# A change to a kernel

A Trainium2 kernel in raw Bass. Each change is traced through the code before it is run; then its result is given, and at the end why.

## The inputs

The reference program's inputs, by name, type and shape:

~~~text
x: float32 [8, 128, 128]
cond_1024: float32 [8, 128]
ctx_1024: float32 [8, 120, 128]
L0_xcond_w_ada: float32 [128, 1152]
L0_xcond_b_ada: float32 [1152]
L0_xcond_w_qkv: float32 [128, 384]
L0_xcond_b_qkv: float32 [384]
L0_xcond_w_so: float32 [128, 128]
L0_xcond_b_so: float32 [128]
L0_xcond_w_q: float32 [128, 128]
L0_xcond_b_q: float32 [128]
L0_xcond_w_kv: float32 [128, 256]
L0_xcond_b_kv: float32 [256]
L0_xcond_w_co: float32 [128, 128]
L0_xcond_b_co: float32 [128]
L0_xcond_w_m1: float32 [128, 1024]
L0_xcond_b_m1: float32 [1024]
L0_xcond_w_m2: float32 [512, 128]
L0_xcond_b_m2: float32 [128]
L1_xcond_W_mod: float32 [128, 768]
L1_xcond_b_mod: float32 [768]
L1_xcond_W_qkv: float32 [128, 384]
L1_xcond_b_qkv: float32 [384]
L1_xcond_W_proj: float32 [128, 128]
L1_xcond_b_proj: float32 [128]
L1_xcond_W_qc: float32 [128, 128]
L1_xcond_b_qc: float32 [128]
L1_xcond_W_kvc: float32 [128, 256]
L1_xcond_b_kvc: float32 [256]
L1_xcond_W_cproj: float32 [128, 128]
L1_xcond_b_cproj: float32 [128]
L1_xcond_W_mlp1: float32 [128, 512]
L1_xcond_b_mlp1: float32 [512]
L1_xcond_W_mlp2: float32 [512, 128]
L1_xcond_b_mlp2: float32 [128]
L2_xcond_Wq: float32 [128, 128]
L2_xcond_bq: float32 [128]
L2_xcond_Wkv: float32 [128, 256]
L2_xcond_bkv: float32 [256]
L2_xcond_Wp: float32 [128, 128]
L2_xcond_bp: float32 [128]
L2_xcond_Wss_q: float32 [128, 256]
L2_xcond_bss_q: float32 [256]
L2_xcond_Wss_kv: float32 [128, 256]
L2_xcond_bss_kv: float32 [256]
L3_xcond_ln1_w: float32 [256, 128]
L3_xcond_ln1_b: float32 [256]
L3_xcond_ln2_w: float32 [256, 128]
L3_xcond_ln2_b: float32 [256]
L3_xcond_ln3_w: float32 [256, 128]
L3_xcond_ln3_b: float32 [256]
L3_xcond_qkv_w: float32 [384, 128]
L3_xcond_sa_out_w: float32 [128, 128]
L3_xcond_q_w: float32 [128, 128]
L3_xcond_k_w: float32 [128, 128]
L3_xcond_v_w: float32 [128, 128]
L3_xcond_ca_out_w: float32 [128, 128]
L3_xcond_ffn_w1: float32 [512, 128]
L3_xcond_ffn_b1: float32 [512]
L3_xcond_ffn_w2: float32 [128, 512]
L3_xcond_ffn_b2: float32 [128]
~~~

## The kernel

This version passes the check below. Parts that the changes do not touch are left out, as marked.

~~~python
from contextlib import ExitStack
import numpy as np
import concourse.bass as bass
from concourse import mybir
F32 = mybir.dt.float32
BF16 = mybir.dt.bfloat16
ALU = mybir.AluOpType
ACT = mybir.ActivationFunctionType
AX = mybir.AxisListType.X
B, L, C, LC = 8, 128, 128, 120
H = 16
D = C // H
G = 4
J = H // G
SHIFT = 32
# ... lines 16 to 21 stand in the diff
NMOD = len(MODS)
NVEC = 2 * NMOD + GATED
class Blk:
    def __init__(self, kind, name, mod=None, eps=1e-6, windows=1, ctx=None, rope=False, bias=True, gate=None, act=None):
        self.kind, self.name, self.mod, self.eps, self.windows = kind, name, mod, eps, windows
        self.ctx, self.rope, self.bias, self.gate, self.act = ctx, rope, bias, gate, act
        self.attn = kind != "mlp"
        self.keys = LC if ctx is not None else L
BLOCKS = [
    Blk("soft", "sa0", mod=0, windows=2, gate=0),
    Blk("topk", "xa0", mod=1, ctx=0, gate=1),
    Blk("mlp", "ml0", mod=2, gate=2, act=ACT.Silu),
    Blk("soft", "sa1", mod=3, gate=3),
    Blk("soft", "xa1", ctx=1),
# ... lines 36 to 41 left out
NBLK = len(BLOCKS)
BIASED = [n for n, k in enumerate(BLOCKS) if k.bias and k.attn]
# ... lines 44 to 55 left out
for _k in BLOCKS:
    for _w, _n in ((("q", 1), ("k", 1), ("v", 1), ("o", 1)) if _k.attn
                   else (("b1", CH * (2 if _k.act == ACT.Silu else 1)), ("b2", 1))):
        if _k.bias:
# ... lines 60 to 68 stand in the diff
        def sem(name):
            return ctx.enter_context(nc.semaphore(name))
        def sems(name, n=G):
            return [sem(f"{name}{i}") for i in range(n)]
        bank_a = [ctx.enter_context(nc.psum_tensor(f"bank_a{i}", [128, 512], F32)) for i in range(2)]
        bank_b = [ctx.enter_context(nc.psum_tensor(f"bank_b{i}", [128, 512], F32)) for i in range(2)]
        bank_o = ctx.enter_context(nc.psum_tensor("bank_o", [128, 512], F32))
        bank_p = ctx.enter_context(nc.psum_tensor("bank_p", [128, 512], F32))
        bank_f = ctx.enter_context(nc.psum_tensor("bank_f", [128, 512], F32))
# ... lines 78 to 81 left out
        c_sb = sb("c_sb", [128, CTOT])
# ... lines 83 to 86 left out
        mods = sb("mods", [128, NVEC * B])
        bprime = sb("bprime", [128, NBLK])
        gbias = sb("gbias", [128, GATED * B])
# ... lines 90 to 96 left out
        half_neg = sb("half_neg", [128, 2 * B])
        ident = c_sb[:, 0:128]
# ... lines 99 to 106 stand in the diff
        rstd = sb("rstd", [128, 2])
        xn = [sb(f"xn{i}", [128, C]) for i in range(2)]
        ht = [sb(f"ht{i}", [128, L]) for i in range(2)]
        cslot = [sb(f"cslot{i}", [128, LC]) for i in range(2)]
# ... lines 111 to 120 stand in the diff
        mres = sb("mres", [128, H])
        mparts = sb("mparts", [128, 3 * H], BF16)
        mt = sb("mt", [128, L], BF16)
        pt = [sb(f"pt{i}", [128, 512]) for i in range(2)]
        ot = sb("ot", [128, 2 * L])
        rec = sb("rec", [128, H])
# ... lines 127 to 136 left out
        x_in, w_in, small_in, wmod_in, ctx_in = sem("x_in"), sems("w_in", 5), sem("small_in"), sem("wmod_in"), sem("ctx_in")
        silu_c, consts_made, pads_zero, pads_made = sem("silu_c"), sem("consts_made"), sem("pads_zero"), sem("pads_made")
        mods_mm, mods_add, mods_made, bp_mm, bp_made = (
            sem("mods_mm"), sem("mods_add"), sem("mods_made"), sem("bp_mm"), sem("bp_made"))
        gb_made = sem("gb_made")
        c_stat, c_aggr, c_eps, c_rstd, c_norm, c_tr, c_out = (
# ... lines 143 to 151 stand in the diff
        t8_done, tmr_done, t16_done, s3_done, mask_done, p_done = (
            sems("t8_done"), sems("tmr_done"), sems("t16_done"), sems("s3_done"), sems("mask_done"), sems("p_done"))
        b_done, pt_done, pv_done = sems("b_done"), sems("pt_done"), sems("pv_done", G - 1)
        o_done, o_free = sem("o_done"), sem("o_free")
        otn_done, rec_done, on_done, ont_done, ontc_done = (
            sem("otn_done"), sem("rec_done"), sem("on_done"), sem("ont_done"), sem("ontc_done"))
        y_done, yt_done, yb_done, xadd_done = sem("y_done"), sem("yt_done"), sem("yb_done"), sem("xadd_done")
        act_done, hid_done = sem("act_done"), sem("hid_done")
        stored = sem("stored")
        def before(n, *kinds):
# ... lines 162 to 167 stand in the diff
            return before(n, "soft")
        def topk_(n):
# ... lines 170 to 176 left out
        class At:
            def __init__(self, eng, n, c, i=None, held=None):
                self.eng, self.n, self.c, self.i, self.held = eng, n, c, i, held
                self.k, self.u = BLOCKS[n], c % 2
            def value(self, scale, add):
                if self.i is None:
                    return scale * self.c + add
                key = (scale, scale * self.c + add)
                if key not in self.held:
                    self.held[key] = self.eng.snap(self.i * (2 * scale) + key[1])
                    self.eng.compute_val(self.held[key])
                return self.held[key]
            def span(self, width, at=0):
                return bass.ds(self.value(width, at), width)
            def one(self, at):
                return bass.ds(self.value(1, at), 1)
            def wait(self, semaphore, base, back=0, carry=None):
                if self.i is None and base + self.c + 1 - back <= 0:
                    return
                value = self.value(1, base + 1 - back)
# ... lines 197 to 202 stand in the diff
        def pipeline(eng, step):
# ... lines 204 to 220 stand in the diff
        def bcol(k, what, at=0):
            c = BCOL[k.name, what] + at
            return b_sb[:, c:c + 1]
        def heads4(ap, n):
            return ap.rearrange("p (j n) -> p j n", n=n)
# ... lines 226 to 231 left out
        def _(sp):
# ... lines 233 to 236 left out
            sp.dma_start(wmod_sb[:], wmod).then_inc(wmod_in, 16)
            sp.dma_start(ctx_sb[0][:], ctx_t).then_inc(ctx_in, 16)
            sp.dma_start(ctxn_sb[:].rearrange("p (b c) -> p b c", b=B), ctx_n.rearrange("b s c -> s b c")).then_inc(ctx_in, 16)
            lo = 0
# ... lines 241 to 248 stand in the diff
        @block.gpsimd
        def _(pool):
# ... lines 251 to 256 stand in the diff
                for t in vpad:
                    last = nc.gpsimd.memset(t[:].rearrange("p (g r) -> p g r", g=G)[:, :, 64 * j + 32 + j:64 * j + 33 + j], 1.0)
# ... lines 259 to 274 left out
            def rstd_of(a):
                u = a.u
                a.wait(aggr_done, all_(a.n), carry=(pads_made, 1))
                a.wait(xn_done, all_(a.n), 2, carry=(pads_made, 1))
                nc.gpsimd.tensor_scalar(vareps[:, u:u + 1], mv[:, 2 * u + 1:2 * u + 2], a.k.eps, None, ALU.add).then_inc(eps_done, 1)
                a.wait(eps_done, all_(a.n))
                nc.gpsimd.tensor_tensor(rstd[:, u:u + 1], vareps[:, u:u + 1], half_neg[:, 0:1], ALU.pow).then_inc(rstd_done, 1)
            def context_of(a):
                if a.k.ctx is None:
                    return
                if a.k.ctx and a.first:
                    pool.wait_ge(c_out, 10)
                if a.k.ctx == 0 and a.first:
# ... lines 288 to 308 stand in the diff
                for g in range(G):
                    cols = slice(g * J * LC, (g + 1) * J * LC)
                    a.wait(s3_done[g], topk_(a.n), carry=(pads_made, 1))
                    nc.gpsimd.tensor_scalar(s3[:, cols], s3[:, cols], TAKEN, None, ALU.is_le).then_inc(mask_done[g], 1)
                    a.wait(mask_done[g], topk_(a.n))
# ... lines 314 to 329 stand in the diff
        @block.scalar
        def _(sc):
            sc.dma_start(x_sb[0:L - SHIFT, :].rearrange("p (b c) -> p b c", b=B), x[:, SHIFT:L, :].rearrange("b t c -> t b c")).then_inc(x_in, 16)
            sc.dma_start(x_sb[L - SHIFT:L, :].rearrange("p (b c) -> p b c", b=B), x[:, 0:SHIFT, :].rearrange("b t c -> t b c")).then_inc(x_in, 16)
# ... lines 334 to 349 left out
            def modulate(a):
                a.wait(xnt_done, all_(a.n))
                a.wait(proj_done, all_(a.n), 2)
                if a.k.mod is None:
                    nc.scalar.activation(ht[a.u][:], bank_p[:, 0:L], ACT.Copy).then_inc(ht_done, 1)
# ... lines 355 to 371 stand in the diff
                    for j in range(J):
                        last = nc.scalar.activation(
                            dst[rows, :].rearrange("p (g r) -> p g r", g=G)[:, :, 72 * j:72 * j + D],
                            bank_m[rows, 128:256].rearrange("p (g j d) -> p g j d", g=G, j=J)[:, :, j, :], ACT.Copy)
                last.then_inc(v_done, 1)
# ... lines 377 to 429 left out
            def heads_out(a):
# ... lines 431 to 433 left out
                nc.scalar.activation(ont[:], bank_f[:, 0:L], ACT.Copy).then_inc(ontc_done, 1)
            def branch_out(a):
                if not a.k.attn:
# ... lines 437 to 456 stand in the diff
                if done is not None:
                    branch_out(done)
                if attn:
# ... lines 460 to 465 stand in the diff
            pipeline(sc, step)
        @block.vector
        def _(ve):
# ... lines 469 to 485 left out
            for e in range(2):
                for b in range(B):
                    last = nc.vector.tensor_scalar(
                        cnorm[:, (e * B + b) * C:(e * B + b + 1) * C], ctxn_sb[:, b * C:(b + 1) * C], cmv[:, 2 * b:2 * b + 1],
# ... lines 490 to 499 stand in the diff
                nc.vector.bn_aggr(mv[:, 2 * u:2 * u + 2], stat[:, 6 * u:6 * u + 6]).then_inc(aggr_done, 1)
            def normalise(a):
                u = a.u
                a.wait(rstd_done, all_(a.n))
                a.wait(xnt_done, all_(a.n), 2)
                nc.vector.tensor_scalar(xn[u][:], x_sb[:, a.span(C)], mv[:, 2 * u:2 * u + 1], rstd[:, u:u + 1],
                                        ALU.subtract, ALU.mult).then_inc(xn_done, 1)
            def rotate(a):
                if not (a.k.attn and a.k.rope):
                    return
# ... lines 510 to 516 stand in the diff
                last.then_inc(ropec_done, 1)
                for at, m, c, s in parts:
                    last = nc.vector.tensor_tensor(ropes[:, at:at + m], bank_p[:, 256 + at:256 + at + m], c_sb[:, CCOL[s]:CCOL[s] + m], ALU.mult)
# ... lines 520 to 527 stand in the diff
                a.wait(mparts_done, soft_(a.n), 1)
                nc.vector.tensor_reduce(nmax[:, g * J:(g + 1) * J], heads4(bank_a[g % 2][:, 0:J * n], n), AX, ALU.max,
                                        negate=True).then_inc(a_free[g], 1)
            def split(a):
                base = soft_(a.n)
# ... lines 533 to 566 left out
            def row_stage(a, g):
                if a.k.kind == "soft":
                    maximum(a, g)
                elif a.k.kind == "topk":
                    take_top(a, g)
            def divide(a):
                if not a.k.attn:
                    return
                a.wait(otn_done, attn_(a.n))
# ... lines 576 to 582 stand in the diff
            def add(a):
                a.wait(yb_done, all_(a.n))
                nc.vector.tensor_tensor(x_sb[:, a.span(C)], x_sb[:, a.span(C)], bank_f[:, 0:C], ALU.add).then_inc(xadd_done, 1)
            def hidden_gate(a):
# ... lines 587 to 590 left out
                for c in range(CH):
                    last = nc.vector.scalar_tensor_tensor(
# ... lines 593 to 634 stand in the diff
            pe.wait_ge(wmod_in, 16)
            pe.wait_ge(silu_c, 1)
            for v in range(NVEC):
                m = v % NMOD if v < 2 * NMOD else v - 2 * NMOD
                src = cond_sb if MODS[m].startswith("L3") else scond_sb
                last = nc.tensor.matmul(bank_p[:, v * B:(v + 1) * B], wmod_sb[:, v * C:(v + 1) * C], src[:], start=True, stop=True)
            last.then_inc(mods_mm, 1)
            for i in range(4):
                if i % 2 == 0:
                    pe.wait_ge(c_norm, i // 2 + 1)
                bank = (bank_b[0], bank_b[1], bank_o, bank_f)[i]
                for r in range(4):
# ... lines 647 to 660 stand in the diff
                if a.first:
                    if a.n and BLOCKS[a.n - 1].attn:
                        pe.wait_ge(qk_done, attn_(a.n))
# ... lines 664 to 670 stand in the diff
                a.wait(ht_done, all_(a.n))
# ... lines 672 to 682 stand in the diff
                        pe.wait_ge(mt_done, soft_(a.n))
                elif k.kind == "soft":
                    a.wait(mt_done, soft_(a.n), 1)
                nc.tensor.matmul(bank_m[0:n, 128:256], src, w(k, "v"), start=True, stop=True).then_inc(proj_done, 1)
            def scores_by_row(a, g):
                u, k = a.u, a.k
# ... lines 689 to 703 stand in the diff
                    return
                a.wait(mparts_done, soft_(a.n), carry=(consts_made, 1))
                a.wait(v_done, attn_(a.n), carry=(consts_made, 1))
                nc.tensor.transpose(bank_m[0:3 * H, 0:L // 2].bitcast(BF16), mparts[:], identb[:]).then_inc(mpt_done, 1)
            def scores_by_key(a, g):
# ... lines 709 to 713 left out
                if k.kind == "topk":
                    a.wait(p_done[g], topk_(a.n))
                    for j in range(J):
                        h = g * J + j
                        last = nc.tensor.transpose(bank[0:LC, j * L:(j + 1) * L], pn[:, h * LC:(h + 1) * LC], ident)
                    last.then_inc(b_done[g], 1)
# ... lines 720 to 740 stand in the diff
                n = k.keys
                q = L // k.windows
                a.wait(pt_done[g], attn_(a.n))
# ... lines 744 to 754 left out
                last.then_inc(pv_done[g] if g < G - 1 else o_done, 1)
            def sums_back(a):
# ... lines 757 to 765 stand in the diff
            def heads_back(a):
                if not a.k.attn:
# ... lines 768 to 770 left out
            def project_out(a):
# ... lines 772 to 774 left out
                nc.tensor.matmul(bank_f[:, 0:L], w(a.k, "o"), ont[:], start=True, stop=True).then_inc(y_done, 1)
            def branch_back(a):
                if a.k.attn:
# ... lines 778 to 784 stand in the diff
                    return
                u, k = a.u, a.k
                a.wait(ht_done, all_(a.n))
# ... lines 788 to 799 left out
            def down(a):
# ... lines 801 to 805 left out
                src = hid[u] if k.act == ACT.Silu else act[u]
                a.wait(o_free, all_(a.n), 1)
# ... lines 808 to 827 stand in the diff
                if done is not None:
# ... lines 829 to 846 stand in the diff
                if rows:
                    scores_by_row(nxt, 2)
                    scores_by_row(nxt, 3)
# ... lines 850 to 868 stand in the diff
def kernel(**inputs):
    import concourse.bacc as bacc
    from concourse.bass_utils import run_bass_kernel_spmd
    a = {k: np.asarray(v) for k, v in inputs.items()}
    def l0(s): return a["L0_xcond_" + s]
    def l1(s): return a["L1_xcond_" + s]
    def l2(s): return a["L2_xcond_" + s]
    def l3(s): return a["L3_xcond_" + s]
    def cut(m, i): return m[..., i * C:(i + 1) * C]
# ... lines 878 to 882 left out
    wmod = np.concatenate([cut(m[0], i) for m, i in scales + shifts + gates], axis=1)
    bmod = np.stack([cut(m[1], i) for m, i in scales + shifts + gates], axis=1)
# ... lines 885 to 908 stand in the diff
    arrays = {
        "x": a["x"], "cond_t": a["cond_1024"].T, "ctx_n": ctx, "ctx_t": ctx.transpose(2, 0, 1).reshape(C, B * LC),
# ... lines 911 to 913 left out
    arrays = {f"in_{k}": np.ascontiguousarray(v) for k, v in arrays.items()}
# ... lines 915 to 920 stand in the diff
~~~

## The check

Each version is built for the chip and then run in the instruction-level simulator with its race detector on. The run must end, and the outputs must be finite and agree with the reference within bounds. A version can fail by a data race, a semaphore race, a deadlock, NaN or inf, wrong values, a read of memory that it has not written, or a refusal by the build. The simulator fills memory that was never written with NaN and refuses most reads of bytes that still belong to an earlier tile.

## Change 1, to the kernel above

~~~diff
--- before.py
+++ after.py
@@ -16,6 +16,11 @@
 HID = 512
 CH = HID // C
 SCALE = float(D) ** -0.5
+S = H // 2
+R = 2 * D
+PARTS = 3
+Q_SLOTS = [(0, 3, 1), (0, 3, 1), (0, 2, 1)]
+K_SLOTS = [(0, 1, 3), (1, 1, 3), (2, 1, 2)]
 TAKEN = -3.0e38
 MODS = ["L0a", "L0c", "L0m", "L1a", "L1m", "L2q", "L2kv", "L31", "L32", "L33"]
 GATED = 5
@@ -60,9 +65,9 @@
             BCOL[_k.name, _w] = _at
             _at += _n
 BTOT = _at
-CCOL = {"ident": 0, "headmask": 128, "sel": 132, "cos": 148, "sin": 276, "cosc": 404, "sinc": 524, "groupmask": 644}
-CTOT = CCOL["groupmask"] + G
-def build(nc, x, cond_t, ctx_n, ctx_t, wmod, bmod, wts, bias, consts, out):
+CCOL = {"ident": 0, "headmask": 128, "sel": 130, "cos": 146, "sin": 274, "cosc": 402, "sinc": 522}
+CTOT = 642
+def build(nc, x, cond_t, ctx_n, ctx_t, wmod, bmod, wts, bias, consts, out, scratch):
     with ExitStack() as ctx:
         def sb(name, shape, dt=F32):
             return ctx.enter_context(nc.sbuf_tensor(name, shape, dt))
@@ -99,8 +104,7 @@
         identb = sb("identb", [128, 128], BF16)
         selcol = c_sb[:, CCOL["sel"]:CCOL["sel"] + H]
         sel = sb("sel", [128, H * 128], BF16)
-        headmask = c_sb[:, CCOL["headmask"]:CCOL["headmask"] + J]
-        groupmask = c_sb[:, CCOL["groupmask"]:CCOL["groupmask"] + G]
+        headmask = [c_sb[:, CCOL["headmask"] + j:CCOL["headmask"] + j + 1] for j in range(2)]
         stat = sb("stat", [128, 2 * 6])
         mv = sb("mv", [128, 2 * 2])
         vareps = sb("vareps", [128, 2])
@@ -111,10 +115,11 @@
         qk = [sb(f"qk{i}", [128, 2 * L]) for i in range(2)]
         ropec = sb("ropec", [128, 2 * L])
         ropes = sb("ropes", [128, 2 * L])
-        qbd = [sb(f"qbd{i}", [128, J * L]) for i in range(2)]
-        kbd = [sb(f"kbd{i}", [128, J * L]) for i in range(2)]
-        qgr = [sb(f"qgr{i}", [128, G * L]) for i in range(2)]
-        kgr = [sb(f"kgr{i}", [128, G * L]) for i in range(2)]
+        parts = [sb(f"parts{i}", [128, PARTS * 2 * L], BF16) for i in range(2)]
+        pres = sb("pres", [128, 2 * L])
+        qst = [sb(f"qst{i}", [128, S * L], BF16) for i in range(2)]
+        kst = [sb(f"kst{i}", [128, S * L], BF16) for i in range(2)]
+        qbd = [sb(f"qbd{i}", [128, 2 * S * L], BF16) for i in range(2)]
         vpad = [sb(f"vpad{i}", [128, H * 64]) for i in range(2)]
         vwin = [[sb(f"vwin{w}_{i}", [128, H * 64]) for i in range(2)] for w in range(2)]
         nmax = sb("nmax", [128, H])
@@ -143,9 +148,11 @@
             sem("c_stat"), sem("c_aggr"), sem("c_eps"), sem("c_rstd"), sem("c_norm"), sem("c_tr"), sem("c_out"))
         st_done, aggr_done, eps_done, rstd_done, xn_done = (
             sem("st_done"), sem("aggr_done"), sem("eps_done"), sem("rstd_done"), sem("xn_done"))
-        xnt_done, ht_done, proj_done = sem("xnt_done"), sem("ht_done"), sem("proj_done")
+        xnt_done, ht_done, qkp_done, proj_done = sem("xnt_done"), sem("ht_done"), sem("qkp_done"), sem("proj_done")
+        ph_done, pr_done, pm_done, parts_done = sem("ph_done"), sem("pr_done"), sem("pm_done"), sem("parts_done")
+        parts_out, q_in, k_in = sems("parts_out", 2), sems("q_in", 2), sems("k_in", 2)
         ctx_copied, ropec_done, ropes_done = sem("ctx_copied"), sem("ropec_done"), sem("ropes_done")
-        qk_done, v_done, kbd_done, qbd_done = sem("qk_done"), sem("v_done"), sem("kbd_done"), sem("qbd_done")
+        qk_done, v_done, qbd_done = sem("qk_done"), sem("v_done"), sem("qbd_done")
         a_done, a_free = sems("a_done"), sems("a_free")
         m1_done, r1_done, m2_done, mparts_done = sem("m1_done"), sem("r1_done"), sem("m2_done"), sem("mparts_done")
         mpt_done, mt_done = sem("mpt_done"), sem("mt_done")
@@ -162,6 +169,8 @@
             return B * sum(k.kind in kinds for k in BLOCKS[:n])
         def all_(n):
             return B * n
+        def xadd_(n):
+            return all_(n) + 1
         def attn_(n):
             return before(n, "soft", "topk")
         def soft_(n):
@@ -197,6 +206,12 @@
                 if carry and self.i is not None:
                     self.eng.wait_ge(*carry)
                 self.eng.wait_ge(semaphore, value)
+            def wait_dma(self, semaphores, base, dmas, back=0):
+                unit = 16 * dmas
+                steps = base // 2 + 1 - back // 2
+                if self.i is None and steps + self.c // 2 <= 0:
+                    return
+                self.eng.wait_ge(semaphores[self.u], self.value(unit // 2, unit * steps - unit // 2 * self.u))
             @property
             def first(self):
                 return self.i is None and self.c == 0
@@ -204,17 +219,18 @@
             def fixed(n, c):
                 n, c = n + c // B, c % B
                 return At(eng, n, c) if 0 <= n < NBLK else None
-            step(None, None, fixed(0, 0), fixed(0, 1))
+            near = (-1, 0, 1, 2, 3)
+            for c in (-3, -2, -1):
+                step(*(fixed(0, c + d) for d in near))
             for n in range(NBLK):
-                for c in (0, 1):
-                    step(*(fixed(n, c + d) for d in (-1, 0, 1, 2)))
+                step(*(fixed(n, d) for d in near))
                 with eng.Fori(0, 2) as i:
-                    for c in (2, 3):
+                    for c in (1, 2):
                         held = {}
-                        step(*(At(eng, n, c + d, i, held) for d in (-1, 0, 1, 2)))
-                for c in (6, 7):
-                    step(*(fixed(n, c + d) for d in (-1, 0, 1, 2)))
-            step(fixed(NBLK, -1), None, None, None)
+                        step(*(At(eng, n, c + d, i, held) for d in near))
+                for c in (5, 6, 7):
+                    step(*(fixed(n, c + d) for d in near))
+            step(fixed(NBLK, -1), None, None, None, None)
         def w(k, what, n=C, at=0):
             c = WCOL[k.name, what] + at
             return w_sb[:, c:c + n]
@@ -241,8 +257,31 @@
             for s, hi in zip(w_in[1:], WSPLIT[1:]):
                 lo = WSPLIT[w_in.index(s) - 1]
                 sp.dma_start(w_sb[:, lo:hi], wts[:, lo:hi]).then_inc(s, 16)
+            part_of = [scratch[u].rearrange("p q f t -> f (p q) t") for u in range(2)]
+            def parts_to_slots(a):
+                if not a.k.attn:
+                    return
+                u = a.u
+                a.wait(parts_done, attn_(a.n))
+                a.wait_dma(q_in, attn_(a.n), len(Q_SLOTS), 2)
+                a.wait_dma(k_in, attn_(a.n), len(K_SLOTS), 2)
+                sp.dma_start(part_of[u], parts[u][:].rearrange("f (pq t) -> f pq t", t=L)).then_inc(parts_out[u], 16)
+                a.wait_dma(parts_out, attn_(a.n), 1)
+                for i, (tensor, slots, sem_in) in enumerate(((qst[u], Q_SLOTS, q_in[u]), (kst[u], K_SLOTS, k_in[u]))):
+                    if i == 0:
+                        a.wait(qbd_done, attn_(a.n), 2)
+                    else:
+                        a.wait(b_done[G - 1], attn_(a.n), 2)
+                    at = 0
+                    for first, n, times in slots:
+                        src = scratch[u][first:first + n, i].rearrange("p (r s) t -> p r (s t)", s=S)
+                        if times > 1:
+                            src = src.broadcast_to([times, R, S * L])
+                        sp.dma_start(tensor[at:at + n * times * R, :], src).then_inc(sem_in, 16)
+                        at += n * times * R
+            pipeline(sp, lambda done, now, nxt, aft, far: parts_to_slots(aft) if aft is not None else None)
             for b in range(B):
-                sp.wait_ge(xadd_done, all_(NBLK - 1) + b + 1)
+                sp.wait_ge(xadd_done, xadd_(NBLK - 1) + b + 1)
                 sp.dma_start(out[b, SHIFT:L, :], x_sb[0:L - SHIFT, b * C:(b + 1) * C]).then_inc(stored, 16)
                 sp.dma_start(out[b, 0:SHIFT, :], x_sb[L - SHIFT:L, b * C:(b + 1) * C]).then_inc(stored, 16)
             sp.wait_ge(stored, 2 * 16 * B)
@@ -251,6 +290,8 @@
             for t in vpad + vwin[0] + vwin[1]:
                 nc.gpsimd.memset(t[:], 0.0)
             nc.gpsimd.memset(mt[:], 0.0)
+            for t in qk:
+                nc.gpsimd.memset(t[:], 0.0)
             nc.gpsimd.memset(half_neg[:], -0.5).then_inc(pads_zero, 1)
             pool.wait_ge(pads_zero, 1)
             for j in range(J):
@@ -288,21 +329,20 @@
                     pool.wait_ge(ctx_in, 32)
                 a.wait(proj_done, all_(a.n), 2)
                 nc.gpsimd.tensor_copy(cslot[a.u][:], ctx_sb[a.k.ctx][:, a.span(LC)]).then_inc(ctx_copied, 1)
-            def head_blocks(a):
-                if not a.k.attn:
-                    return
-                u, n = a.u, a.k.keys
-                a.wait(qk_done, attn_(a.n))
-                a.wait(o_done, all_(a.n), 2)
-                def spread(dst, at, m, mask):
-                    return nc.gpsimd.tensor_tensor(
-                        heads4(dst[:, 0:4 * m], m), qk[u][:, None, at:at + m].broadcast_to([128, 4, m]),
-                        mask[:, :, None].broadcast_to([128, 4, m]), ALU.mult)
-                spread(qgr[u], 0, L, groupmask)
-                spread(kbd[u], L, n, headmask).then_inc(kbd_done, 1)
-                if a.k.kind == "soft":
-                    spread(kgr[u], L, n, groupmask)
-                    spread(qbd[u], 0, L, headmask).then_inc(qbd_done, 1)
+            def split_qk(a):
+                if not a.k.attn:
+                    return
+                u, base, n = a.u, attn_(a.n), 2 * L
+                high, middle, low = (parts[u][:, p * n:(p + 1) * n] for p in range(PARTS))
+                a.wait(qk_done, base)
+                a.wait_dma(parts_out, base, 1, 2)
+                nc.gpsimd.tensor_copy(high, qk[u][:]).then_inc(ph_done, 1)
+                a.wait(ph_done, base)
+                nc.gpsimd.tensor_tensor(pres[:], qk[u][:], high, ALU.subtract).then_inc(pr_done, 1)
+                a.wait(pr_done, base)
+                nc.gpsimd.tensor_copy(middle, pres[:]).then_inc(pm_done, 1)
+                a.wait(pm_done, base)
+                nc.gpsimd.tensor_tensor(low, pres[:], middle, ALU.subtract).then_inc(parts_done, 1)
             def keep_top(a):
                 if a.k.kind != "topk":
                     return
@@ -314,16 +354,12 @@
                     a.wait(a_free[g], attn_(a.n))
                     a.wait(b_done[g], attn_(a.n), 1)
                     nc.gpsimd.tensor_tensor(pn[:, cols], ex[:, cols], s3[:, cols], ALU.mult).then_inc(p_done[g], 1)
-            def step(done, now, nxt, aft):
-                if now is None and nxt is not None:
-                    rstd_of(nxt)
-                    context_of(nxt)
+            def step(done, now, nxt, aft, far):
                 if aft is not None:
-                    rstd_of(aft)
-                if nxt is not None:
-                    head_blocks(nxt)
-                if aft is not None:
-                    context_of(aft)
+                    split_qk(aft)
+                if far is not None:
+                    rstd_of(far)
+                    context_of(far)
                 if nxt is not None:
                     keep_top(nxt)
             pipeline(pool, step)
@@ -355,17 +391,22 @@
                 else:
                     nc.scalar.activation(ht[a.u][:], bank_p[:, 0:L], ACT.Identity, bias=mods[:, a.one((NMOD + a.k.mod) * B)],
                                          scale=mods[:, a.one(a.k.mod * B)]).then_inc(ht_done, 1)
-            def qkv_out(a):
+            def qk_out(a):
+                if not a.k.attn or a.k.rope:
+                    return
+                u, n, k = a.u, a.k.keys, a.k
+                a.wait(qkp_done, attn_(a.n))
+                a.wait(parts_done, attn_(a.n), 2)
+                if a.first and a.n == 0:
+                    sc.wait_ge(pads_made, 1)
+                nc.scalar.activation(qk[u][:, 0:L], bank_p[:, 0:L], ACT.Identity, bias=bcol(k, "q"))
+                nc.scalar.activation(qk[u][:, L:L + n], bank_p[:, L:L + n], ACT.Identity, bias=bcol(k, "k")).then_inc(qk_done, 1)
+            def v_out(a):
                 if not a.k.attn:
                     return
                 u, n, k = a.u, a.k.keys, a.k
                 a.wait(proj_done, all_(a.n))
                 a.wait(o_done, all_(a.n), 2)
-                if a.first and a.n == 0:
-                    sc.wait_ge(pads_made, 1)
-                if not k.rope:
-                    nc.scalar.activation(qk[u][:, 0:L], bank_p[:, 0:L], ACT.Identity, bias=bcol(k, "q"))
-                    nc.scalar.activation(qk[u][:, L:L + n], bank_p[:, L:L + n], ACT.Identity, bias=bcol(k, "k")).then_inc(qk_done, 1)
                 for wd in range(k.windows):
                     rows = slice(64 * wd, 64 * wd + 64) if k.windows == 2 else slice(0, n)
                     dst = vwin[wd][u] if k.windows == 2 else vpad[u]
@@ -437,20 +478,21 @@
                     return
                 a.wait(y_done, attn_(a.n))
                 gated(a, yt[:], bank_f[:, 0:L]).then_inc(yt_done, 1)
-            def step(done, now, nxt, aft):
+            def step(done, now, nxt, aft, far):
                 attn = now is not None and now.k.attn
-                if nxt is not None:
-                    modulate(nxt)
+                if aft is not None:
+                    modulate(aft)
                 if attn:
                     maxima_out(now)
+                if aft is not None:
+                    qk_out(aft)
+                if attn:
                     weights_out(now, 0)
                 if nxt is not None:
-                    qkv_out(nxt)
+                    v_out(nxt)
                 if attn:
                     weights_out(now, 1)
                 if done is not None:
-                    if done.first and done.n == 0:
-                        sc.wait_ge(gb_made, 1)
                     heads_out(done)
                 if attn:
                     weights_out(now, 2)
@@ -460,6 +502,8 @@
                     weights_out(now, 3)
                 if now is not None:
                     result_out(now)
+                    if now.first and now.n == 0:
+                        sc.wait_ge(gb_made, 1)
                 if nxt is not None:
                     top_exp(nxt)
                     hidden_out(nxt)
@@ -490,10 +534,11 @@
                         crstd[:, e * B + b:e * B + b + 1], ALU.subtract, ALU.mult)
                 last.then_inc(c_norm, 1)
             ve.wait_ge(x_in, 32)
+            nc.vector.tensor_copy(rec[:, 0:1], ident[:, 0:1]).then_inc(xadd_done, 1)
             def stats(a):
                 u = a.u
                 if a.n:
-                    a.wait(xadd_done, all_(a.n - 1))
+                    a.wait(xadd_done, xadd_(a.n - 1))
                 a.wait(rstd_done, all_(a.n), 2)
                 nc.vector.bn_stats(stat[:, 6 * u:6 * u + 6], x_sb[:, a.span(C)]).then_inc(st_done, 1)
                 a.wait(st_done, all_(a.n), carry=(x_in, 32))
@@ -510,7 +555,7 @@
                 u, n, base = a.u, a.k.keys, rope_(a.n)
                 parts = [(0, L, "cos", "sin")]
                 parts.append((L, n, "cosc", "sinc") if a.k.ctx is not None else (L, n, "cos", "sin"))
-                a.wait(proj_done, all_(a.n))
+                a.wait(qkp_done, attn_(a.n))
                 a.wait(qk_done, attn_(a.n), 1)
                 for at, m, c, s in parts:
                     last = nc.vector.tensor_tensor(ropec[:, at:at + m], bank_p[:, at:at + m], c_sb[:, CCOL[c]:CCOL[c] + m], ALU.mult)
@@ -520,8 +565,17 @@
                 last.then_inc(ropes_done, 1)
                 a.wait(ropec_done, base)
                 a.wait(ropes_done, base)
-                a.wait(o_done, all_(a.n), 2)
+                a.wait(parts_done, attn_(a.n), 2)
                 nc.vector.tensor_tensor(qk[u][:, 0:L + n], ropec[:, 0:L + n], ropes[:, 0:L + n], ALU.add).then_inc(qk_done, 1)
+            def spread(a):
+                if not a.k.attn:
+                    return
+                u = a.u
+                a.wait_dma(q_in, attn_(a.n), len(Q_SLOTS))
+                a.wait(b_done[G - 1], attn_(a.n), 2)
+                for j in range(2):
+                    last = nc.vector.tensor_scalar(qbd[u][:, j * S * L:(j + 1) * S * L], qst[u][:], headmask[j], None, ALU.mult)
+                last.then_inc(qbd_done, 1)
             def maximum(a, g):
                 n = L // a.k.windows if a.k.ctx is None else LC
                 a.wait(a_done[g], attn_(a.n))
@@ -576,7 +630,6 @@
                 f = bank_f[:, 0:4 * 64].rearrange("p (g r) -> p g r", g=G)
                 nc.vector.reciprocal(rec[:].rearrange("p (g j) -> p g j", g=G), f[:, :, 32:36]).then_inc(rec_done, 1)
                 a.wait(rec_done, attn_(a.n))
-                a.wait(ont_done, attn_(a.n), 1)
                 nc.vector.tensor_tensor(
                     on[:].rearrange("p (g j d) -> p g j d", g=G, j=J), f[:, :, 0:32].rearrange("p g (j d) -> p g j d", d=D),
                     rec[:].rearrange("p (g j) -> p g j", g=G)[:, :, :, None].broadcast_to([128, G, J, D]), ALU.mult).then_inc(on_done, 1)
@@ -593,42 +646,40 @@
                         out=hid[u][:, c * L:(c + 1) * L], in0=bank_a[u][:, c * L:(c + 1) * L], scalar=bcol(a.k, "b1", CH + c),
                         in1=act[u][:, c * L:(c + 1) * L], op0=ALU.add, op1=ALU.mult)
                 last.then_inc(hid_done, 1)
-            def step(done, now, nxt, aft):
+            def attention_biases():
+                ve.wait_ge(bp_mm, 1)
+                for i, n in enumerate(BIASED):
+                    nc.vector.tensor_tensor(bprime[:, n:n + 1], bank_f[:, i:i + 1], bcol(BLOCKS[n], "o"), ALU.add)
+                for n, k in enumerate(BLOCKS):
+                    if not k.attn:
+                        last = nc.vector.tensor_copy(bprime[:, n:n + 1], bcol(k, "b2"))
+                last.then_inc(bp_made, 1)
+                ve.wait_ge(bp_made, 1)
+                for n, k in enumerate(BLOCKS):
+                    if k.gate is not None:
+                        gate = mods[:, (2 * NMOD + k.gate) * B:(2 * NMOD + k.gate + 1) * B]
+                        last = nc.vector.tensor_scalar(gbias[:, k.gate * B:(k.gate + 1) * B], gate, bprime[:, n:n + 1], None, ALU.mult)
+                last.then_inc(gb_made, 1)
+            def step(done, now, nxt, aft, far):
+                if now is not None and now.first and now.n == 0:
+                    attention_biases()
                 if done is not None:
                     divide(done)
-                if now is None and nxt is not None:
-                    stats(nxt)
-                    normalise(nxt)
+                if far is not None:
+                    stats(far)
                 if aft is not None:
-                    stats(aft)
-                if nxt is not None:
-                    rotate(nxt)
-                if aft is not None:
-                    normalise(aft)
-                if nxt is not None:
-                    row_stage(nxt, 0)
+                    rotate(aft)
+                if far is not None:
+                    normalise(far)
                 if done is not None:
                     add(done)
                 if nxt is not None:
-                    for g in range(1, G):
+                    spread(nxt)
+                    for g in range(G):
                         row_stage(nxt, g)
                     if nxt.k.kind == "soft":
                         split(nxt)
                     hidden_gate(nxt)
-                if now is None and nxt is not None:
-                    ve.wait_ge(bp_mm, 1)
-                    for i, n in enumerate(BIASED):
-                        nc.vector.tensor_tensor(bprime[:, n:n + 1], bank_f[:, i:i + 1], bcol(BLOCKS[n], "o"), ALU.add)
-                    for n, k in enumerate(BLOCKS):
-                        if not k.attn:
-                            last = nc.vector.tensor_copy(bprime[:, n:n + 1], bcol(k, "b2"))
-                    last.then_inc(bp_made, 1)
-                    ve.wait_ge(bp_made, 1)
-                    for n, k in enumerate(BLOCKS):
-                        if k.gate is not None:
-                            gate = mods[:, (2 * NMOD + k.gate) * B:(2 * NMOD + k.gate + 1) * B]
-                            last = nc.vector.tensor_scalar(gbias[:, k.gate * B:(k.gate + 1) * B], gate, bprime[:, n:n + 1], None, ALU.mult)
-                    last.then_inc(gb_made, 1)
             pipeline(ve, step)
         @block.tensor
         def _(pe):
@@ -647,14 +698,17 @@
                     at = (4 * i + r) * C
                     last = nc.tensor.transpose(bank[:, r * LC:(r + 1) * LC], cnorm[:, at:at + C], c_sb[0:LC, 0:LC])
                 last.then_inc(c_tr, 1)
-            for s in w_in:
-                pe.wait_ge(s, 16)
-            pe.wait_ge(c_out, 10)
-            for i, n in enumerate(BIASED):
-                last = nc.tensor.matmul(bank_f[:, i:i + 1], w(BLOCKS[n], "o"), bcol(BLOCKS[n], "v"), start=True, stop=True)
-            last.then_inc(bp_mm, 1)
+            pe.wait_ge(w_in[0], 16)
             pe.wait_ge(mods_made, 1)
             pe.wait_ge(consts_made, 1)
+            def rest_of_setup():
+                for s in w_in[1:]:
+                    pe.wait_ge(s, 16)
+                pe.wait_ge(c_out, 10)
+                for i, n in enumerate(BIASED):
+                    last = nc.tensor.matmul(bank_f[:, i:i + 1], w(BLOCKS[n], "o"), bcol(BLOCKS[n], "v"), start=True, stop=True)
+                last.then_inc(bp_mm, 1)
+                pe.wait_ge(bp_made, 1)
             def transpose_x(a):
                 a.wait(xn_done, all_(a.n))
                 a.wait(ht_done, all_(a.n), 1)
@@ -664,7 +718,7 @@
                 elif a.k.attn:
                     a.wait(qk_done, attn_(a.n), 1)
                 nc.tensor.transpose(bank_p[:, 0:L], xn[a.u][:], ident).then_inc(xnt_done, 1)
-            def project(a):
+            def project_qk(a):
                 if not a.k.attn:
                     return
                 u, k, n = a.u, a.k, a.k.keys
@@ -672,11 +726,17 @@
                 if k.ctx is not None:
                     a.wait(ctx_copied, cross_(a.n))
                 src = cslot[u][:, 0:n] if k.ctx is not None else ht[u][:]
-                nc.tensor.matmul(bank_p[:, 0:L], w(k, "q"), ht[u][:], start=True, stop=True)
-                nc.tensor.matmul(bank_p[:, L:L + n], w(k, "k"), src, start=True, stop=True)
+                last = nc.tensor.matmul(bank_p[:, 0:L], w(k, "q"), ht[u][:], start=True, stop=True)
+                last = nc.tensor.matmul(bank_p[:, L:L + n], w(k, "k"), src, start=True, stop=True)
                 if k.rope:
                     nc.tensor.matmul(bank_p[:, 256:256 + L], w(k, "qr"), ht[u][:], start=True, stop=True)
-                    nc.tensor.matmul(bank_p[:, 384:384 + n], w(k, "kr"), src, start=True, stop=True)
+                    last = nc.tensor.matmul(bank_p[:, 384:384 + n], w(k, "kr"), src, start=True, stop=True)
+                last.then_inc(qkp_done, 1)
+            def project_v(a):
+                if not a.k.attn:
+                    return
+                u, k, n = a.u, a.k, a.k.keys
+                src = cslot[u][:, 0:n] if k.ctx is not None else ht[u][:]
                 a.wait(v_done, attn_(a.n), 1)
                 if a.first:
                     if a.n:
@@ -689,15 +749,18 @@
                 nw = k.windows
                 n = L // nw if k.ctx is None else LC
                 if g == 0:
-                    a.wait(kbd_done, attn_(a.n))
+                    a.wait(qbd_done, attn_(a.n))
+                    a.wait_dma(k_in, attn_(a.n), len(K_SLOTS))
                 if a.first and g == 0 and a.n and BLOCKS[a.n - 1].act == ACT.Silu:
                     pe.wait_ge(hid_done, mlp_(a.n))
                 a.wait(a_free[g - 2], attn_(a.n), 0 if g >= 2 else 1)
                 for wd in range(nw):
-                    out_rows = slice(64 * wd, 64 * wd + 64) if nw == 2 else slice(0, L)
-                    rhs = heads4(kbd[u][:, 0:J * k.keys], k.keys)[:, :, wd * n:(wd + 1) * n]
-                    queries = qgr[u][:, g * L + out_rows.start:g * L + out_rows.stop]
-                    last = nc.tensor.matmul(bank_a[g % 2][out_rows, 0:J * n], queries, rhs, start=True, stop=True)
+                    rows = slice(64 * wd, 64 * wd + 64) if nw == 2 else slice(0, L)
+                    for j in range(J):
+                        s, hj = g * 2 + j // 2, j % 2
+                        last = nc.tensor.matmul(
+                            bank_a[g % 2][rows, j * n:(j + 1) * n], qbd[u][:, (hj * S + s) * L + rows.start:(hj * S + s) * L + rows.stop],
+                            kst[u][:, s * L + wd * n:s * L + wd * n + n], start=True, stop=True)
                 last.then_inc(a_done[g], 1)
             def maxima_in(a):
                 if a.k.kind != "soft":
@@ -720,21 +783,25 @@
                     return
                 nw = k.windows
                 n, q = (L // nw if k.ctx is None else LC), L // nw
-                if g == 0:
-                    a.wait(qbd_done, soft_(a.n))
                 for wd in range(nw):
-                    out_rows = slice(n * wd, n * wd + n)
-                    rhs = heads4(qbd[u][:], L)[:, :, wd * q:(wd + 1) * q]
-                    nc.tensor.matmul(bank[out_rows, 0:J * q], kgr[u][:, g * k.keys + n * wd:g * k.keys + n * wd + n], rhs,
-                                     start=True, stop=False, skip_group_check=True)
+                    for s in (2 * g, 2 * g + 1):
+                        queries = qbd[u][:].rearrange("p (j s t) -> p j s t", j=2, s=S)[:, :, s, wd * q:(wd + 1) * q]
+                        at = s % 2 * 2 * q
+                        nc.tensor.matmul(bank[n * wd:n * wd + n, at:at + 2 * q], kst[u][:, s * L + n * wd:s * L + n * wd + n], queries,
+                                         start=True, stop=False, skip_group_check=True)
+            def less_maxima(a, g):
+                k = a.k
+                if k.kind == "topk":
+                    return
+                nw = k.windows
+                n, q = (L // nw if k.ctx is None else LC), L // nw
                 if g == 0:
                     a.wait(mt_done, soft_(a.n), carry=(consts_made, 1))
                 for wd in range(nw):
-                    out_rows = slice(n * wd, n * wd + n)
                     for j in range(J):
                         h = g * J + j
-                        last = nc.tensor.matmul(bank[out_rows, j * q:(j + 1) * q], sel[:, h * 128:h * 128 + n], mt[:, wd * q:(wd + 1) * q],
-                                                start=False, stop=True, skip_group_check=True)
+                        last = nc.tensor.matmul(bank_b[g % 2][n * wd:n * wd + n, j * q:(j + 1) * q], sel[:, h * 128:h * 128 + n],
+                                                mt[:, wd * q:(wd + 1) * q], start=False, stop=True, skip_group_check=True)
                 last.then_inc(b_done[g], 1)
             def weigh(a, g):
                 u, k = a.u, a.k
@@ -757,9 +824,7 @@
                 if not a.k.attn:
                     return
                 a.wait(o_free, all_(a.n))
-                a.wait(xadd_done, all_(a.n), 1)
-                if a.first and a.n == 0:
-                    pe.wait_ge(bp_made, 1)
+                a.wait(xadd_done, xadd_(a.n), 1)
                 for i in range(2):
                     last = nc.tensor.transpose(bank_f[:, i * L:(i + 1) * L], ot[:, i * L:(i + 1) * L], ident)
                 last.then_inc(otn_done, 1)
@@ -778,7 +843,7 @@
                     a.wait(yt_done, attn_(a.n))
                 else:
                     a.wait(o_free, all_(a.n))
-                    a.wait(xadd_done, all_(a.n), 1)
+                    a.wait(xadd_done, xadd_(a.n), 1)
                 nc.tensor.transpose(bank_f[:, 0:C], yt[:], ident).then_inc(yb_done, 1)
             def hidden(a):
                 if a.k.attn:
@@ -808,20 +873,28 @@
                 for c in range(CH):
                     last = nc.tensor.matmul(bank_o[:, 0:L], w(k, "w2", C, c * C), src[:, c * L:(c + 1) * L], start=(c == 0), stop=(c == CH - 1))
                 last.then_inc(o_done, 1)
-            def step(done, now, nxt, aft):
+            def step(done, now, nxt, aft, far):
                 attn = now is not None and now.k.attn
                 rows = nxt is not None and nxt.k.attn
-                if nxt is not None:
-                    transpose_x(nxt)
+                if aft is not None:
+                    transpose_x(aft)
+                if now is not None and now.first and now.n == 0:
+                    rest_of_setup()
+                if attn:
+                    scores_by_key(now, 0)
                 if done is not None:
                     sums_back(done)
                 if attn:
                     maxima_in(now)
-                    scores_by_key(now, 0)
+                    scores_by_key(now, 1)
+                if aft is not None:
+                    project_qk(aft)
+                if attn:
+                    less_maxima(now, 0)
                 if nxt is not None:
-                    project(nxt)
-                if attn:
-                    scores_by_key(now, 1)
+                    project_v(nxt)
+                if attn:
+                    less_maxima(now, 1)
                     weigh(now, 0)
                 elif now is not None:
                     down(now)
@@ -829,18 +902,18 @@
                     heads_back(done)
                 if attn:
                     scores_by_key(now, 2)
+                    less_maxima(now, 2)
                     weigh(now, 1)
                 if done is not None:
                     project_out(done)
                 if attn:
                     scores_by_key(now, 3)
-                if rows:
-                    scores_by_row(nxt, 0)
-                if attn:
+                    less_maxima(now, 3)
                     weigh(now, 2)
                 if done is not None:
                     branch_back(done)
                 if rows:
+                    scores_by_row(nxt, 0)
                     scores_by_row(nxt, 1)
                 if attn:
                     weigh(now, 3)
@@ -850,19 +923,20 @@
                 elif nxt is not None:
                     hidden(nxt)
             pipeline(pe, step)
+FEATURES = np.array([D * (2 * s + r // D) + r % D for r in range(R) for s in range(S)])
 def shape_constants():
     c = np.zeros((128, CTOT), np.float32)
     p = np.arange(128)
     c[:, 0:128] = np.eye(128)
-    c[p, CCOL["headmask"] + p // D % J] = 1.0
-    c[p, CCOL["groupmask"] + p // (D * J)] = 1.0
+    c[p, CCOL["headmask"] + p % R // D] = 1.0
     r = np.arange(3 * H)
     c[r, CCOL["sel"] + r % H] = 1.0
     half = D // 2
     inv = (1.0 / np.float32(10000.0) ** (np.arange(half, dtype=np.float32) / np.float32(half))).astype(np.float32)
-    sign = np.where(p % D < half, -1.0, 1.0).astype(np.float32)[:, None]
+    feature = FEATURES % D
+    sign = np.where(feature < half, -1.0, 1.0).astype(np.float32)[:, None]
     for cs, sn, pos in (("cos", "sin", (np.arange(L) + SHIFT) % L), ("cosc", "sinc", np.arange(LC))):
-        ang = pos.astype(np.float32)[None, :] * inv[p % half][:, None]
+        ang = pos.astype(np.float32)[None, :] * inv[feature % half][:, None]
         c[:, CCOL[cs]:CCOL[cs] + len(pos)] = np.cos(ang)
         c[:, CCOL[sn]:CCOL[sn] + len(pos)] = np.sin(ang) * sign
     return c
@@ -885,24 +959,29 @@
     swap = (np.arange(C) // D) * D + (np.arange(C) + D // 2) % D
     def down(m): return m.reshape(CH, C, C).transpose(1, 0, 2).reshape(C, HID)
     def cols(v): return list(v.reshape(-1, C))
+    def biases(v, n):
+        return [u[FEATURES] if i < n else u for i, u in enumerate(cols(v))]
+    def spread(m, n, extra=slice(None)):
+        return np.concatenate([cut(m, i)[:, extra][:, FEATURES] if i < n else cut(m, i) for i in range(m.shape[1] // C)], axis=1)
+    qkv3 = l3("qkv_w").T
     w = {
-        "sa0": [cut(l0("w_qkv"), 0), cut(l0("w_qkv"), 1), cut(l0("w_qkv"), 2), l0("w_so")],
-        "xa0": [l0("w_q"), l0("w_kv"), l0("w_co")],
+        "sa0": [spread(l0("w_qkv"), 2), l0("w_so")],
+        "xa0": [spread(l0("w_q"), 1), spread(l0("w_kv"), 1), l0("w_co")],
         "ml0": [l0("w_m1"), down(l0("w_m2"))],
-        "sa1": [l1("W_qkv"), l1("W_proj")],
-        "xa1": [l1("W_qc"), l1("W_kvc"), l1("W_cproj")],
+        "sa1": [spread(l1("W_qkv"), 2), l1("W_proj")],
+        "xa1": [spread(l1("W_qc"), 1), spread(l1("W_kvc"), 1), l1("W_cproj")],
         "ml1": [l1("W_mlp1"), down(l1("W_mlp2"))],
-        "xa2": [l2("Wq"), l2("Wkv"), l2("Wp")],
-        "sa3": [cut(l3("qkv_w").T, 0), cut(l3("qkv_w").T, 1), cut(l3("qkv_w").T, 0)[:, swap], cut(l3("qkv_w").T, 1)[:, swap],
-                cut(l3("qkv_w").T, 2), l3("sa_out_w").T],
-        "xa3": [l3("q_w").T, l3("k_w").T, l3("q_w").T[:, swap], l3("k_w").T[:, swap], l3("v_w").T, l3("ca_out_w").T],
+        "xa2": [spread(l2("Wq"), 1), spread(l2("Wkv"), 1), l2("Wp")],
+        "sa3": [spread(qkv3[:, 0:2 * C], 2), spread(qkv3[:, 0:2 * C], 2, swap), cut(qkv3, 2), l3("sa_out_w").T],
+        "xa3": [spread(l3("q_w").T, 1), spread(l3("k_w").T, 1), spread(l3("q_w").T, 1, swap), spread(l3("k_w").T, 1, swap),
+                l3("v_w").T, l3("ca_out_w").T],
         "ml3": [l3("ffn_w1").T, down(l3("ffn_w2").T)],
     }
     bs = {
-        "sa0": cols(l0("b_qkv")) + cols(l0("b_so")), "xa0": cols(l0("b_q")) + cols(l0("b_kv")) + cols(l0("b_co")),
-        "ml0": cols(l0("b_m1")) + cols(l0("b_m2")), "sa1": cols(l1("b_qkv")) + cols(l1("b_proj")),
-        "xa1": cols(l1("b_qc")) + cols(l1("b_kvc")) + cols(l1("b_cproj")), "ml1": cols(l1("b_mlp1")) + cols(l1("b_mlp2")),
-        "xa2": cols(l2("bq")) + cols(l2("bkv")) + cols(l2("bp")), "sa3": [], "xa3": [],
+        "sa0": biases(l0("b_qkv"), 2) + cols(l0("b_so")), "xa0": biases(l0("b_q"), 1) + biases(l0("b_kv"), 1) + cols(l0("b_co")),
+        "ml0": cols(l0("b_m1")) + cols(l0("b_m2")), "sa1": biases(l1("b_qkv"), 2) + cols(l1("b_proj")),
+        "xa1": biases(l1("b_qc"), 1) + biases(l1("b_kvc"), 1) + cols(l1("b_cproj")), "ml1": cols(l1("b_mlp1")) + cols(l1("b_mlp2")),
+        "xa2": biases(l2("bq"), 1) + biases(l2("bkv"), 1) + cols(l2("bp")), "sa3": [], "xa3": [],
         "ml3": cols(l3("ffn_b1")) + cols(l3("ffn_b2")),
     }
     ctx = a["ctx_1024"]
@@ -915,6 +994,7 @@
     nc = bacc.Bacc("TRN2", target_bir_lowering=False, num_devices=1)
     args = [nc.dram_tensor(k, v.shape, mybir.dt.from_np(v.dtype), kind="ExternalInput").ap() for k, v in arrays.items()]
     args.append(nc.dram_tensor("out_0", (B, L, C), F32, kind="ExternalOutput").ap())
+    args.append(nc.dram_tensor("scratch", (2, PARTS, 2, C, L), BF16, kind="Internal").ap())
     build(nc, *args)
     r = run_bass_kernel_spmd(nc, [arrays], core_ids=[0])
     return r.results[0]["out_0"]
~~~

### Trace

1. The hunks in order.
 - Constants: `S`=8, `R`=16, `PARTS`=3, `Q_SLOTS`, `K_SLOTS`. `CCOL` shrinks, `CTOT`=642.
 - Buffers: `kbd`, `qgr`, `kgr` go. `parts`, `pres`, `qst`, `kst` arrive, and `qbd` becomes BF16 [128, 2048].
 - Semaphores: `qkp_done`, `ph_done`, `pr_done`, `pm_done`, `parts_done`, `parts_out`, `q_in`, `k_in`. `xadd_` adds 1.
 - `wait_dma` is new; `pipeline` has five places.
 - SP: `parts_to_slots` through DRAM `scratch`.
 - Pool: `qk` memsets, `split_qk`.
 - Scalar: `qk_out` and `v_out` separated, `gb_made` wait moved.
 - Vector: extra `xadd_done` increment, `spread`, the `ont_done` wait removed, `attention_biases`.
 - PE: `rest_of_setup`, `project_qk`/`project_v`, new score matmuls, `less_maxima` apart from `scores_by_key`.
 - Host: `FEATURES` order for q and k weights, biases and rope tables.

2. Slot layout. Q rows: 3·16 + 3·16 + 2·16 = 128. K rows: 1·3·16 + 1·3·16 + 1·2·16 = 128. Pairing gives q high, middle, low against k high, the same against k middle, and q high, middle against k low. `scratch[u][first:first+n, i]` is [n, 128, 128], and "p (r s) t -> p r (s t)" makes [n, 16, 1024]. `FEATURES` puts feature D*(2s + r//D) + r%D at r*8+s, so slot s holds heads 2s and 2s+1, with r//8 naming the head. `headmask` p%16//8 matches. The destination is [48, 1024] against a source of [3, 16, 1024]: equal element counts. The printed lines do not show whether the builder requires equal ranks.

3. Pipeline indices. c=-3 gives far=(0,0), c=-2 gives aft=(0,0), c=-1 gives nxt=(0,0). The loop runs c=1,2 then 3,4, with far at most 7; then 5, 6, 7, and far=8 becomes (n+1,0). Each item passes each place once.
 `done` inside the loop now reaches c=0 at i=0. For block 0, a `back` of 1 there would make a value of 0. `xadd_` lifts `sums_back` to 0+1+0+1-1 = 1, which the added `rec` copy supplies. `add` for (n,c) raises the count to 8n+c+2; `stats` of the next block waits 8(n-1)+1+c+1 relative to its own n, which matches. SP's final wait also matches.

4. `wait_dma`. For `q_in`, unit=48; value(24, 48·steps − 24u) is 48(steps + c//2). For c=0 this is 48; c=2 gives 96; c=3 with u=1 gives 24·3+48−24 = 96. In the loop 2·24·i adds 48 per trip, which agrees. Could two items' DMAs share a count? Before the next three of a parity, SP waits for the full count of item c-2, so no partial count can be mistaken. The Trainium skill's DMA page says only the full increment means landed, and these waits ask for that.

5. Reuse of the new buffers.
 - `scratch[u]` and `parts[u]`: rewritten only after `q_in`/`k_in` of c-2 and `parts_out` of c-2.
 - `qst[u]`: SP waits `qbd_done` of c-2, its only reader.
 - `kst[u]`: SP waits `b_done[G - 1]` of c-2, after PE's row and key reads.
 - `qbd[u]`: `spread` waits the same `b_done`.
 - `qk[u]`: writers wait `parts_done` of c-2, after both reads in `split_qk`. The memset, and after it the 128-key items of sa0, give columns 248 to 255 a value before the first 120-key block.
 - `pres`: one buffer, written and read by Pool alone; each rewrite follows a wait on `ph_done`, whose increment comes from a Pool copy issued after the previous item's reads.

6. Does removing `a.wait(ont_done, attn_(a.n), 1)` leave `on` open? `divide` waits `otn_done` of this item. `sums_back` incremented it only after `xadd_done` of the previous item, which follows `yb_done`, `yt_done`, `y_done` and so the previous `ont` transpose. Closed by that chain.

7. Could the steps deadlock? At step s, SP's `kst` load for s+2 needs `b_done[3]`(s). PE reaches that after `project_qk`(s+2), which needs only `ht_done`. `scores_by_row`(s+1) needs `k_in`(s+1), loaded after `b_done[3]`(s-1). The cycle does not form. `rest_of_setup` waits `bp_made`, and Vector's `attention_biases` opens the same step, so it answers.

8. Row scores. Head 4g+j uses s=2g+j//2, hj=j%2. Each of four matmuls writes `bank_a[rows, j*n:(j+1)*n]` with `start=True, stop=True`. Does a later start hurt the earlier columns? It clears only bits and nothing adds there afterwards, so the data survives.

9. Key scores, soft blocks. The old code made one matmul of J*q columns per window with `start=True`, then sixteen-row `sel` matmuls with `start=False`. The new code has `for s in (2 * g, 2 * g + 1):` with `at = s % 2 * 2 * q` and `start=True, stop=False, skip_group_check=True`.
 Take sa1, windows=1, g=0, q=n=128. s=0 starts on `bank_b[0][0:128, 0:256]`; bits of columns 0 to 255 become set. s=1 starts on `bank_b[0][0:128, 256:512]`, same bank, same four quadrants. The Trainium skill's PSUM page says a first matmul clears the written bits of the whole 2 KiB bank over the quadrants written, keeping data. Columns 0 to 255 now hold scores with clear bits; 256 to 511 have set bits.

10. Then `less_maxima` writes column blocks j*128 with `start=False`. j=0 and j=1 land in 0 to 255 with clear bits: the negated maximum overwrites the scores. j=2 and j=3 add properly. Does anything between restore the bits? Between them PE issues `sums_back`, `maxima_in` and the other bank's key scores; none writes `bank_b[0]`.
 Do the two windows of sa0 escape? Rows 0-63 and 64-127 are separate quadrants, but inside each window s=0 and s=1 still share them, at columns 0 to 127 and 128 to 255. The loss is the same. For 120 keys (xa1), 120 rows round to four quadrants, also the same. `skip_group_check=True` removes the simulator's objection.

11. What follows. For half the heads of every soft block and item, each key of a query receives the same exponent argument, the negated maximum alone. The division by the row sum turns that into uniform attention: usually finite, and unlike the reference. Overflow would need a strongly negative maximum; nothing printed suggests it.

12. Weighing. Buffer reuse, counts and step order close. The lost partial sum occurs on every schedule, since both starts and the later additions lie on PE in program order. Builder acceptance of the unequal DMA ranks is a smaller open matter. The forecast is finite but wrong outputs.

Verdict before the run: it gives wrong values (chance of passing: 8 in 100).

### Result

The version produced NaN or inf.

~~~text
NonfiniteError: dt.float32@bank_b0_set:[[512, 120], [1, 512]]_acted has 120 nonfinite elements, 0.1953125%
~~~

## Trying a fix

Steps 9 and 10 found it: the second start clears the first slot's bits, so its scores are replaced by the negated maximum. In `bank_b0`, 120 of 120 × 512 elements, likely one head and query over 120 keys, is the overflow that step 11 left open.

~~~diff
--- before.py
+++ after.py
@@ -789,5 +789,5 @@
                         at = s % 2 * 2 * q
                         nc.tensor.matmul(bank[n * wd:n * wd + n, at:at + 2 * q], kst[u][:, s * L + n * wd:s * L + n * wd + n], queries,
-                                         start=True, stop=False, skip_group_check=True)
+                                         start=s == 2 * g, stop=False, skip_group_check=True)
             def less_maxima(a, g):
                 k = a.k
~~~

The first slot's start clears the bank's bits in its window's quadrants. The second slot finds its own columns clear, overwrites them and sets their bits, leaving the first slot's bits set. All four maxima then add. Window 1 starts its own quadrants. Row scores need no change, since nothing adds there. No count or buffer changes. The remaining risk is a fault in a later block or in the values that the early stop hid. Chance of passing: 86 in 100.

The patched version passed the check.

The pass confirms that the second start was the fault, and that no later block or value hid another that this check catches. It does not show that the nonfinite elements were an overflow, which the try only inferred, nor which item held them; the patched version was not run on a chip. The patch cures the fault and gives up neither overlap nor any part of the change.

## Why change 1 failed

The rule that decides the case is on the Trainium skill's PSUM page: a starting matmul clears the written bits of the whole 2 KiB bank over the quadrants it writes and keeps the data, and a later matmul without a start overwrites wherever the bit is clear. Before the change, one matmul per window covered all `J * q` columns, so no second start in the same quadrants fell between the scores and the added maxima. A chip would be harmed too: the page reports this clearing as measured on silicon, with no error raised (this kernel on a chip: not run).

The trace in hindsight. Steps 9 and 10 reach the cause. Step 11 went wrong with "Overflow would need a strongly negative maximum; nothing printed suggests it." It assumed that the lost scores would leave a tame exponent.

The printed code subtracts the row maximum, `negate=True` in `maximum`, and only the score plus that term is bounded by about zero. With the score gone, nothing printed bounds minus the maximum. Nonfinite values should have ranked above wrong values.

There are smaller slips. Step 9's "sixteen-row `sel` matmuls" is wrong: those matmuls read all 128 rows of `sel`, and its source `selcol` is nonzero in 3·16 = 48 of them. Step 10 omits `project_qk` from the work between; it writes `bank_p`, so the conclusion stands. Step 7's "needs only `ht_done`" omits `ctx_copied`, which `project_qk` also waits for when `k.ctx is not None`; Pool issues that copy one step earlier, so the conclusion stands. The rank question of step 2 is settled: the kernel got past the build, and the patched version passed with those DMAs unchanged.

To carry over. When one accumulating matmul is split into several starts within one PSUM bank and quadrant, check which written bits survive for the later additions. If the lost term was what kept an exponent's argument at or below zero, weigh overflow as well as merely wrong values in the forecast.
